# A change to a kernel

A Trainium2 kernel in raw Bass. Each change is traced through the code before it is run; then its result is given, and at the end why.

## The inputs

From the reference program:

~~~python
kernel_name = 'mk_adaln_attn_ffn_d1_seqx_r4_c9ca4f'
~~~

The reference program's inputs, by name, type and shape:

~~~text
x: float32 [4, 512, 512]
fside_BxSxS_0: float32 [4, 512, 512]
cond_512: float32 [4, 128]
L0_cond_w: float32 [512]
L0_cond_u: float32 [512]
L0_attn_ln1_g: float32 [512]
L0_attn_ln1_b: float32 [512]
L0_attn_ln2_g: float32 [512]
L0_attn_ln2_b: float32 [512]
L0_attn_tm_w: float32 [512]
L0_attn_tm_u: float32 [512]
L0_attn_tm_mu_r: float32 [512]
L0_attn_tm_mu_k: float32 [512]
L0_attn_tm_mu_v: float32 [512]
L0_attn_tm_Wr: float32 [512, 512]
L0_attn_tm_Wk: float32 [512, 512]
L0_attn_tm_Wv: float32 [512, 512]
L0_attn_tm_Wout: float32 [512, 512]
L0_attn_cm_mu_r: float32 [512]
L0_attn_cm_mu_k: float32 [512]
L0_attn_cm_Wr: float32 [512, 512]
L0_attn_cm_Wk: float32 [512, 512]
L0_attn_cm_Wv: float32 [512, 512]
L0_cond2_w: float32 [512]
L0_cond2_u: float32 [512]
L0_ffn_gate_w: float32 [32, 512]
L0_ffn_gate_bias: float32 [32]
L0_ffn_fc1_w: float32 [256, 512]
L0_ffn_fc2_w: float32 [512, 256]
L0_ffn_w1: float32 [32, 256, 256]
L0_ffn_w2: float32 [32, 256, 256]
L0_ffn_shared_up_w: float32 [1024, 512]
L0_ffn_shared_down_w: float32 [512, 1024]
~~~

## The kernel

This version passes the check below. Parts that the changes do not touch are left out, as marked.

~~~python
import math
from contextlib import ExitStack
import concourse.bass as bass
from concourse import mybir
F32 = mybir.dt.float32
ALU = mybir.AluOpType
ACT = mybir.ActivationFunctionType
AX = mybir.AxisListType
P = 128
VECTORS = ['cond_w', 'cond2_w', 'cond_u', 'cond2_u', 'tm_u', 'ln1_g', 'ln1_b', 'ln2_g', 'ln2_b',
           'mu_r', 'mu_k', 'mu_v', 'cm_mu_r', 'cm_mu_k']
SQUARES = ['Wr', 'Wk', 'Wv', 'Wout', 'cWr', 'cWk', 'cWv']
# ... lines 13 to 27 left out
def build(nc, A):
    B, C, T = A['xT'].shape
    K = C // P
    E = A['gateT'].shape[1]
    LAT = A['fc1T'].shape[1]
    KL = LAT // P
    INTER = A['w1T'].shape[2]
    KI = INTER // P
    SH = A['upT'].shape[1]
    KS = SH // P
    TT = T // P
    NT = B * TT
    G = 4
    EG = E // G
    TOPG, TOPK = 2, 8
    SLOT_BLOCKS = -(-((B * T * TOPK + E * (P - 1)) // P) // 4) * 4
    assert T == 512 and C == 512 and B == 4 and K == 4
    ROW = LAT + 24
    AT_W, AT_POS, AT_TOKEN = LAT, LAT + TOPK, LAT + 2 * TOPK
# ... lines 47 to 51 left out
    with ctx:
# ... lines 53 to 83 left out
        MIXES = ['mu_r', 'mu_k', 'mu_v', 'cm_mu_r', 'cm_mu_k']
        mix_columns = place(3, len(MIXES), K)
        MUG, RESTG, FIRSTB = (mix_columns[:, n] for n in range(3))
        XN = place(B, K, T)
        kept = top[0]
        W = {n: place(K, C) for n in SQUARES}
        H = place(K, T)
        MR, MK, MV = (place(K, T) for _ in range(3))
        NR, NK = (place(K, T) for _ in range(2))
        PROD = place(K, T)
        R2S = place(K, T)
        K2S = MK
        vec = R2S[:, 0, 0:len(VECTORS) * K].rearrange("p (v k) -> p v k", k=K)
        SIGS = place(2, T)
        SRt, SKt = SIGS[:, 0], SIGS[:, 1]
        XA = place(K, T)
        XF = place(K, T)
        RS, TMP = (place(T) for _ in range(2))
        decay, scratch32 = (TMP[:, n * 32:n * 32 + 2 * K * B].rearrange("p (w k b) -> p w k b", w=2, k=K) for n in range(2))
        def side(b, m):
            if isinstance(b, int) and b == B - 1:
                return XA[:, 2 + m] if m < 2 else SIGS[:, m - 2]
            if m < 2:
                return Q2[:, m]
            return XA[:, m - 2] if isinstance(b, int) and b == B - 2 else NK[:, m - 2]
        def side_made(b, m):
            if isinstance(b, int) and b >= B - 2:
                return 8 * (B - 1) + K * (b - B + 2) + m + 1
            return 8 * (b + 1) + ORDER.index((1, m)) + 1
        def xs_out(b, m):
            return XS[:, b, m] if isinstance(b, int) and b == B - 1 else side(b, m)
        at_keys = top[0]
        KV = place(2, T)
        EK, EV = (place(T) for _ in range(2))
        EU, EUV = (place(2, T) for _ in range(2))
        F = place(2, 2, T)
        INV = place(T)
        Q2 = place(2, T)
        ZROW = NR[:, 0, 0:ROW]
        ZEROS = 8
        RKV = ((0, 1, 2), (3, 4, 7))
        O_BANK = (0, 1, 3, 4)
        def mix_banks(b):
            if isinstance(b, int) and b == B - 1:
                return dict(k2=(3, 4, 0, 1), r2=(7, 2, 3, 4), v2=(0, 1, 7, 2))
            return dict(k2=(0, 1, 3, 4), r2=(2, 7, 0, 1), v2=(3, 4, 2, 7))
        def V(name, k):
            return vec[:, VECTORS.index(name), k:k + 1]
        DECAY = psum[:, 6, 0:2 * K * B].rearrange("p (w k b) -> p w k b", w=2, k=K)
        STAT = psum[:, 5, :]
        def dcol_of(table, it):
            return table[:, it['w'], it['k'], bass.ds(it['b'], 1)]
        def column(table, name, k):
            return table[:, MIXES.index(name), k:k + 1]
        def mixed(which):
            return (MIXES[:3], (MR, MK, MV)) if which == 1 else (MIXES[:2:-1], (NK, NR))
        def bank(n):
            return psum[:, n, :]
        S = {n: sem(n) for n in '''
            params_loaded ones_ready cond_summed cond_ready rest_ready log_exp columns_ready
            keys_clipped keys_exp bonus_exp ev_ready euv_ready fwd_done bwd_done den_ready num_ready inv_ready scaled_by_inv fin_done
            gates_ready
            k_loaded0 k_loaded1
            first_x_loaded xa_loaded sigx_ready y_tile
            z1_ready sq1_ready mean1_done var1_done rs1_ready norm1_ready own1_ready mix1_ready
            z2_ready sq2_ready mean2_done var2_done rs2_ready norm2_ready own2_ready mix2_ready mix_columns shifts_ready
            r_mm k_mm v_mm o_mm r2_mm k2_mm v2_mm
            r_evac k_evac v_evac o_evac r2_evac k2_evac k2_ready v2_evac
# ... lines 152 to 158 stand in the diff
            t1_mm xT_copied m1_mm h_relu h_ready t2_mm hT_copied m2_mm y_copied
            combined yT_mm yT_ready fc2_loaded fc2_mm out_ready out_stored0
            '''.split()}
        w_loaded = {n: sem("loaded_" + n) for n in SQUARES}
        xs_in = [sem(f"xs_in{b}") for b in range(B)]
        y_added = [sem(f"y_added{r}") for r in range(RING)]
        sums_loaded = [sem(f"sums_loaded{b}") for b in range(B)]
        def item(i, half, b, k, w, par):
            return dict(i=i, half=half, b=b, k=k, w=w, par=par, prev=None)
        first_items = [item(k, k // 2, 0, k, 0, k % 2) for k in range(K)]
        ORDER = [(1, 0)] + [(0, k) for k in range(K)] + [(1, k) for k in range(1, K)]
        def body_items(b):
            return [item(8 * b + j, 4 * b + j // 2, b - 1 if w else b + 1, k, w, j % 2)
                    for j, (w, k) in enumerate(ORDER)]
        second_items = [item(K + k, (K + k) // 2, 1, k, 0, k % 2) for k in range(K)]
        last_items = [item(8 * (B - 1) + j, 4 * (B - 1) + j // 2, B - 2 + j // K, j % K, 1, j % 2) for j in range(8)]
        def view(dram, b):
            return dram[b].rearrange("(k p) t -> p k t", p=P)
        NB = SLOT_BLOCKS
        NP = NB // 2
        top[0] = kept
        W1 = place(E, KL, INTER)
        top[0] = kept
        XS = place(B, K, T)
        UPW = place(K, SH)
        DOWNW = place(KS, C)
        assert top[0] == kept + E * KL * INTER
        region2 = top[0]
        W2 = place(E, KI, LAT)
        end2 = top[0]
        top[0] = region2
        place(8)
        FG = place(K, LAT + E)
        BIAS = place(E)
        SC = place(NT, E)
        assert top[0] <= region2 + K * T
        SB, SEL, EQ, PRE, RM, CW = (place(NT, E) for _ in range(6))
        M8 = place(NT * G, 8)
        GS, GM, OFF = (place(NT, G) for _ in range(3))
        RK, RE = (place(NT, G, G) for _ in range(2))
        LOWER = place(G, G)
        T8 = place(NT, 8)
        CNT, TOT = (place(NT) for _ in range(2))
        COL, INC = (place(E, NT) for _ in range(2))
        RM2 = place(E, NT)
        MANY = place(E, NT)
        NBK, ENDB, START = (place(E) for _ in range(3))
        EBL = place(NB, E)
        EQ3 = arena[:, top[0] - NB * E:top[0] - NB * E + NT * TOPK * E]\
            .rearrange("p (n j e) -> p n j e", n=NT, j=TOPK)
        EBF = place(NB)
        STRICT = place(P)
        JCOL = place(NT)
        ICOL = place(NB)
        assert top[0] <= end2, (top[0], end2)
        top[0] = kept
        YB = place(B, RING, TT, LAT)
        assert top[0] <= region2
        top[0] = region2
        YL = place(2, KL, T)
        YR = place(NT, LAT)
        YP = place(2, TT, LAT)
        assert top[0] <= end2
        top[0] = end2
        HS = place(KS, T)
        hs_end = top[0]
        assert top[0] <= at_keys
        top[0] = at_keys
        XLR = place(NT, ROW)
        rings_end = top[0]
        IDENT = place(P)
        POS = place(NT, TOPK)
        POSU = POS.bitcast(mybir.dt.uint32)
        TOKEN = place(NT)
        SLOT = place(NB)
        EB = place(NB)
        EBU = EB.bitcast(mybir.dt.uint32)
        DEST = place(NB)
        DESTU = DEST.bitcast(mybir.dt.uint32)
        WS = place(NB)
        EQW = place(2, 2, TOPK)
        FC2 = place(KL, C)
        after = top[0]
        top[0] = end2
        XTB = place(2, 2, KL, P)
        HB = place(2, 2, INTER)
        HTB = place(2, 2, KI, P)
        assert top[0] <= hs_end
        XGB = place(4, 2, ROW)
        YO = place(4, 2, LAT)
        assert top[0] <= rings_end
        top[0] = after
        def ld(sp, dst, name):
            return sp.dma_start(dst, A[name].rearrange("(k p) d -> p k d", p=P))
        def pair(dram, i):
            return dram[bass.ds(2 * i, 2)].rearrange("c p d -> p c d")
        def xg_load(sp, i, q, h):
            if not (isinstance(i, int) and i < 4):
                sp.wait_ge(S['t1_mm'], i - 3)
                sp.wait_ge(S['meta_ready'], i - 3)
                sp.sem_inc(S['sp_settled'], 1)
            sp.dma_start(XGB[:, q], pair(slots_in, i)).then_inc(S[f'xg_loaded{q}'], 16)
        def stored(b):
            return 16 * (2 * b + 3)
        def front_done(eng):
            for q in range(2):
                eng.wait_ge(S[f'xs_stored{q}'], stored(B - 2))
            eng.wait_ge(S['xs_ready'], 4 * B)
        def part2_early_sp(sp, bs):
            if 0 in bs:
                sp.wait_ge(S['v_mm'], 4 * B)
                ld(sp, FG[:, :, 0:LAT], 'fc1T').then_inc(S['fg_loaded'], 16)
                ld(sp, FG[:, :, LAT:], 'gateT').then_inc(S['fg_loaded'], 16)
                sp.dma_start(BIAS, A['bias'].partition_broadcast(P)).then_inc(S['bias_loaded'], 16)
            for q in range(2):
                sp.wait_ge(S[f'xs_stored{q}'], stored(bs[-1]))
            for b in bs:
                sp.dma_start(XS[:, b], view(xs_dram, b)).then_inc(xs_in[b], 16)
            if 0 not in bs:
                sp.wait_ge(S['r2_mm'], 4 * B)
                ld(sp, UPW, 'upT').then_inc(S['up_loaded'], 16)
        def part2_sp(sp):
            front_done(sp)
            ld(sp, DOWNW, 'downT').then_inc(S['down_loaded'], 16)
            w1 = A['w1T'].rearrange("e (k p) i -> p e k i", p=P)
            w2 = A['w2T'].rearrange("e (k p) i -> p e k i", p=P)
            quarter = E // 4
            def load_w1(n):
                sp.dma_start(W1[:, n * quarter:(n + 1) * quarter], w1[:, n * quarter:(n + 1) * quarter])\
                  .then_inc(S['w1_loaded'], 16)
            sp.wait_ge(S['routed'], 2)
            ld(sp, FC2, 'fc2T').then_inc(S['fc2_loaded'], 16)
            for e in range(0, E, quarter):
                sp.dma_start(W2[:, e:e + quarter], w2[:, e:e + quarter]).then_inc(S['w2_loaded'], 16)
            sp.wait_ge(S['up_mm'], KS * 2)
            load_w1(0)
# ... lines 295 to 303 stand in the diff
                for q in range(4):
                    xg_load(sp, 4 * h + q + 4, q, h)
            for r in range(RING):
                sp.wait_ge(y_added[r], 16 * (NB // RING))
            for b in range(B):
                for r in range(RING):
                    sp.dma_start(YB[:, b, r], sums[r][b * T:(b + 1) * T].rearrange("(n p) d -> p n d", p=P))\
                      .then_inc(sums_loaded[b], 16)
            for b in range(B):
                for m in range(K):
                    sp.wait_ge(S['out_ready'], 4 * b + m + 1)
                    sp.dma_start(view(A['out'], b)[:, m, :], XN[:, b, m]).then_inc(S['out_stored0'], 16)
            sp.wait_ge(S['out_stored0'], 16 * B * K)
        def part3_pool(pool):
            front_done(pool)
            pool.wait_ge(S['v2_mm'], 4 * B)
            pool.memset(IDENT, 0.0)
            pool.memset(STRICT, 1.0).then_inc(S['ident_ready'], 1)
            pool.wait_ge(S['ident_ready'], 1)
            pool.affine_select(out=IDENT, in_=IDENT, compare_op=ALU.not_equal, fill=1.0, base=0,
                               pattern=[[-1, P]], channel_multiplier=1)
            pool.affine_select(out=STRICT, in_=STRICT, compare_op=ALU.is_gt, fill=0.0, base=0,
                               pattern=[[1, P]], channel_multiplier=-1)
            pool.iota(JCOL, pattern=[[P, NT]], base=0, channel_multiplier=0, allow_small_or_imprecise_dtypes=True)
            pool.iota(TOKEN, pattern=[[P, NT]], base=0, channel_multiplier=1, allow_small_or_imprecise_dtypes=True)
            pool.iota(SLOT, pattern=[[P, NB]], base=1, channel_multiplier=1, allow_small_or_imprecise_dtypes=True)
            pool.iota(ICOL, pattern=[[1, NB]], base=0, channel_multiplier=0,
                      allow_small_or_imprecise_dtypes=True).then_inc(S['ident_ready'], 1)
            pool.wait_ge(S['routed'], 1)
            pool.wait_ge(S['rows_copied'], NT)
            for q in range(2):
                pool.wait_ge(S[f'slots_zeroed{q}'], 16 * ZEROS // 2)
            rows_in = slots_in.rearrange("i p d -> (i p) d")
            for n in range(NT):
# ... lines 338 to 347 stand in the diff
                pool.wait_ge(S['meta_ready'], i + 1)
                for c in range(2):
                    g = 2 * i + c
                    if g >= RING:
                        pool.wait_ge(y_added[g % RING], 16 * (g // RING))
# ... lines 353 to 358 stand in the diff
                b, tt = divmod(n, TT)
                if n == 0:
                    pe.wait_ge(S['fg_loaded'], 32)
                if tt == 0:
                    pe.wait_ge(*((xs_in[b], 16) if b < B - 1 else (S['xs_ready'], 4 * B)))
                if n == 8:
                    pe.wait_ge(S['v2_evac'], 4 * B)
                if 3 <= n < 8 or n >= 11:
                    pe.wait_ge(S['rows_copied'], n - 2)
                    pe.wait_ge(S['logits_copied'], n - 2)
                for k in range(K):
                    ins = pe.matmul(bank(FG_BANK[n])[:, 0:LAT + E], XS[:, b, k, tt * P:(tt + 1) * P], FG[:, k],
                                    start=(k == 0), stop=(k == K - 1))
                ins.then_inc(S['fg_mm'], 1)
        def logits(act, tiles):
            for n in tiles:
                act.wait_ge(S['fg_mm'], n + 1)
                act.activation(SC[:, n], bank(FG_BANK[n])[:, LAT:LAT + E], ACT.Copy).then_inc(S['logits_copied'], 1)
        def rows(dve, tiles):
            for n in tiles:
                dve.wait_ge(S['logits_copied'], n + 1)
                dve.tensor_copy(XLR[:, n, 0:LAT], bank(FG_BANK[n])[:, 0:LAT]).then_inc(S['rows_copied'], 1)
        def part2_pe(pe):
            def product(out, w, x, m, kt):
# ... lines 383 to 408 stand in the diff
                pe.wait_ge(S['ident_ready'], 2)
# ... lines 410 to 419 stand in the diff
                        for c in range(2)]
            def t1(i, q, h):
                pe.wait_ge(S[f'xg_loaded{q}'], 16 * h + 16)
                if not (isinstance(i, int) and i < 2):
                    pe.wait_ge(S['xT_copied'], i - 1)
                for c in range(2):
                    for k in range(KL):
                        ins = pe.transpose(bank(q % 2)[:, (c * KL + k) * P:(c * KL + k + 1) * P],
                                           XGB[:, q, c, k * P:(k + 1) * P], IDENT)
                ins.then_inc(S['t1_mm'], 1)
            def m1(i, q, h, e):
                pe.wait_ge(S['xT_copied'], i + 1)
                if not (isinstance(i, int) and i < 2):
                    pe.wait_ge(S['h_relu'], i - 1)
                for c in range(2):
                    for k in range(KL):
                        ins = pe.matmul(bank(2 + q % 2)[:, c * INTER:(c + 1) * INTER], XTB[:, q % 2, c, k],
                                        W1[:, bass.ds(e[c], 1), k].rearrange("p o i -> p (o i)"),
                                        start=(k == 0), stop=(k == KL - 1))
                ins.then_inc(S['m1_mm'], 1)
            def t2(i, q, h):
                pe.wait_ge(S['h_ready'], i + 1)
                if not (isinstance(i, int) and i < 2):
                    pe.wait_ge(S['hT_copied'], i - 1)
                for c in range(2):
                    for k in range(KI):
                        ins = pe.transpose(bank(4 + q % 2)[:, (c * KI + k) * P:(c * KI + k + 1) * P],
                                           HB[:, q % 2, c, k * P:(k + 1) * P], IDENT)
                ins.then_inc(S['t2_mm'], 1)
            def m2(i, q, h, e):
                pe.wait_ge(S['hT_copied'], i + 1)
                if not (isinstance(i, int) and i < 2):
                    pe.wait_ge(S['y_copied'], i - 1)
                for c in range(2):
                    for k in range(KI):
                        ins = pe.matmul(bank(6 + q % 2)[:, c * LAT:(c + 1) * LAT], HTB[:, q % 2, c, k],
                                        W2[:, bass.ds(e[c], 1), k].rearrange("p o i -> p (o i)"),
                                        start=(k == 0), stop=(k == KI - 1))
                ins.then_inc(S['m2_mm'], 1)
            def four(h, first, last):
                known = {}
                for q in range(4):
                    def at(f, d, *more):
                        f(4 * h + q + d, (q + d) % 4, h + (q + d) // 4, *more)
                    if not (last and q > 2):
                        known[q + 1] = experts(4 * h + q + 1)
                    if q < 2 and not (first and q == 0):
                        known[q - 1] = experts(4 * h + q - 1)
                    if not (last and q > 1):
                        at(t1, 2)
                    if not (last and q > 2):
                        at(m1, 1, known[q + 1])
# ... lines 472 to 478 stand in the diff
            pe.wait_ge(S['up_relu'], KS * B)
            t1(0, 0, 0)
            t1(1, 1, 0)
            m1(0, 0, 0, experts(0))
            four(0, True, False)
            with pe.Fori(1, NP // 4 - 1) as h:
                four(h, False, False)
            four(NP // 4 - 1, False, True)
            m2(NP - 1, 3, NP // 4 - 1, experts(NP - 1))
            def latent(b):
                pe.wait_ge(S['combined'], b + 1)
                if b >= 2:
                    pe.wait_ge(S['yT_ready'], KL * (b - 1))
                for k in range(KL):
                    for tt in range(TT):
                        ins = pe.transpose(bank(3 + 2 * (b % 2) + k)[:, tt * P:(tt + 1) * P],
                                           YR[:, b * TT + tt, k * P:(k + 1) * P], IDENT)
                    ins.then_inc(S['yT_mm'], 1)
            def fc2(b):
                pe.wait_ge(S['yT_ready'], KL * (b + 1))
                for m in range(K):
                    if b:
                        pe.wait_ge(S['out_ready'], 4 * (b - 1) + m + 1)
                    product(bank((7, 0, 1, 2)[m]), FC2, [YL[:, b % 2, k] for k in range(KL)], m, KL)\
                        .then_inc(S['fc2_mm'], 1)
            pe.wait_ge(S['y_copied'], NP)
            pe.wait_ge(S['fc2_loaded'], 16)
            for b in range(B):
                latent(b)
                fc2(b)
        def part2_act(act, step):
            logits(act, range(8, NT))
            front_done(act)
            act.wait_ge(S['logits_copied'], NT)
            act.activation(SC, SC, ACT.Sigmoid).then_inc(S['sig_ready'], 1)
            def shared(b):
# ... lines 515 to 523 stand in the diff
            shared(0)
            shared(1)
            shared(2)
            shared(3)
            def relu(i, q, h):
                act.wait_ge(S['m1_mm'], i + 1)
                if not (isinstance(i, int) and i < 2):
                    act.wait_ge(S['t2_mm'], i - 1)
                act.activation(HB[:, q % 2].rearrange("p c i -> p (c i)"), bank(2 + q % 2), ACT.Relu)\
                   .then_inc(S['h_relu'], 1)
            def hT(i, q, h):
                act.wait_ge(S['t2_mm'], i + 1)
                if not (isinstance(i, int) and i < 2):
                    act.wait_ge(S['m2_mm'], i - 1)
                act.activation(HTB[:, q % 2].rearrange("p c k s -> p (c k s)"), bank(4 + q % 2), ACT.Copy)\
                   .then_inc(S['hT_copied'], 1)
            def result(i, q, h):
                act.wait_ge(S['m2_mm'], i + 1)
                if not (isinstance(i, int) and i < 4):
                    for c in range(2):
                        act.wait_ge(y_added[(2 * q + c) % RING], 32 * h + 16 * (q // 2) - 16)
                act.activation(YO[:, q].rearrange("p c d -> p (c d)"), bank(6 + q % 2), ACT.Copy)\
                   .then_inc(S['y_copied'], 1)
            def four(h, first, last):
                for q in range(4):
                    if not (last and q > 2):
                        relu(4 * h + q + 1, (q + 1) % 4, h + (q + 1) // 4)
                    hT(4 * h + q, q, h)
                    if not (first and q == 0):
                        result(4 * h + q - 1, (q + 3) % 4, h - (q == 0))
            relu(0, 0, 0)
            four(0, True, False)
            four(1, False, False)
            with act.Fori(2, NP // 4 - 1) as h:
                four(h, False, False)
            four(NP // 4 - 1, False, True)
            result(NP - 1, 3, NP // 4 - 1)
            for b in range(B):
                for k in range(KL):
                    act.wait_ge(S['yT_mm'], KL * b + k + 1)
                    if k == 0 and b >= 2:
                        act.wait_ge(S['fc2_mm'], 4 * (b - 1))
                    act.activation(YL[:, b % 2, k], bank(3 + 2 * (b % 2) + k), ACT.Copy).then_inc(S['yT_ready'], 1)
        def part2_dve(dve, step):
            def did(ins):
                step.did(ins)
                step.wait()
            rows(dve, range(8, NT))
            front_done(dve)
            dve.memset(XLR[:, :, LAT:ROW], 0.0)
            dve.memset(LOWER, 0.0)
            dve.memset(RM, 1.0)
            dve.memset(MANY, 1.0)
            did(dve.memset(RM2, 1.0))
            for g in range(1, G):
                dve.memset(LOWER[:, g, 0:g], 1.0)
            dve.memset(RM2[:, :, 0], 0.0)
            did(dve.memset(RM[:, :, 0], 0.0))
            dve.wait_ge(S['sig_ready'], 1)
            dve.wait_ge(S['bias_loaded'], 16)
            bias = BIAS.rearrange("p (o e) -> p o e", o=1).to_broadcast([P, NT, E])
            did(dve.tensor_tensor(SB, SC, bias, ALU.add))
            groups = SB.rearrange("p n (g e) -> p (n g) e", g=G)
            for j in range(NT * G):
                ins = dve.max(M8[:, j], groups[:, j])
            did(ins)
            did(dve.tensor_tensor(GS.rearrange("p n g -> p (n g)"), M8[:, :, 0], M8[:, :, 1], ALU.add))
            own = GS.rearrange("p n (g o) -> p n g o", o=1).to_broadcast([P, NT, G, G])
# ... lines 592 to 606 left out
            eighth = T8[:, :, TOPK - 1:TOPK].to_broadcast([P, NT, E])
# ... lines 608 to 612 left out
            did(dve.tensor_scalar(CNT, CNT, -1.0, float(TOPK), ALU.mult, ALU.add))
            over = lambda v: v.rearrange("p (n o) -> p n o", o=1).to_broadcast([P, NT, E])
# ... lines 615 to 622 left out
            did(dve.tensor_scalar(COL, bank(6).rearrange("p (n e) -> p e n", n=NT), float(C), None, ALU.mult))
            did(dve.tensor_tensor_scan(flat(INC), flat(RM2), flat(COL), 0.0, ALU.mult, ALU.add))
            total = INC[:, :, NT - 1:NT].to_broadcast([P, E, NT])
            ramp = JCOL.rearrange("p (o j) -> p o j", o=1).to_broadcast([P, E, NT])
# ... lines 627 to 633 left out
            did(dve.tensor_tensor(INC, INC, START.rearrange("p (e o) -> p e o", o=1).to_broadcast([P, E, NT]), ALU.add))
            did(dve.tensor_tensor(SB, bank(5).rearrange("p (n e) -> p n e", n=NT), INC.rearrange("p e n -> p n e"), ALU.add))
            did(dve.tensor_tensor(SB, SB, SEL, ALU.mult))
            PLACES = XLR[:, :, AT_POS:AT_POS + TOPK]
# ... lines 638 to 646 left out
            def weigh(g):
                of = slice(TT * g, TT * (g + 1))
                slot_rows = SB[:, of].rearrange("p n (o e) -> p n o e", o=1).to_broadcast([P, TT, TOPK, E])
                eight = PLACES[:, of].rearrange("p n (j o) -> p n j o", o=1).to_broadcast([P, TT, TOPK, E])
                shares = CW[:, of].rearrange("p n (o e) -> p n o e", o=1).to_broadcast([P, TT, TOPK, E])
                did(dve.tensor_tensor(EQ3[:, of], slot_rows, eight, ALU.is_equal))
                did(dve.tensor_tensor(EQ3[:, of], EQ3[:, of], shares, ALU.mult))
                dve.tensor_reduce(XLR[:, of, AT_W:AT_W + TOPK], EQ3[:, of], AX.X, ALU.add).then_inc(S['weighed'], 1)
# ... lines 655 to 661 left out
            ends = ENDB.rearrange("p (o e) -> p o e", o=1).to_broadcast([P, NB, E])
            dve.wait_ge(S['weighed'], NT // TT)
            did(dve.tensor_tensor(EBL, ends, ICOL.rearrange("p (i o) -> p i o", o=1).to_broadcast([P, NB, E]), ALU.is_le))
            down_tile(dve, 0, 3)
            did(dve.tensor_reduce(EBF, EBL, AX.X, ALU.add))
            dve.tensor_scalar(EBU, EBF, float(E - 1), None, ALU.min).then_inc(S['routed'], 1)
            down(dve, 1)
            down(dve, 2)
            down(dve, 3)
            def xT(i, q, h):
                dve.wait_ge(S['t1_mm'], i + 1)
                if not (isinstance(i, int) and i < 2):
                    dve.wait_ge(S['m1_mm'], i - 1)
                dve.tensor_copy(XTB[:, q % 2].rearrange("p c k s -> p (c k s)"), bank(q % 2)).then_inc(S['xT_copied'], 1)
            def meta(i, q):
                mine = bass.ds(2 * i, 2)
                places = SLOT[:, mine].rearrange("p (c o) -> p c o", o=1).to_broadcast([P, 2, TOPK])
                step.did(dve.tensor_tensor(EQW[:, q % 2], XGB[:, q, :, AT_POS:AT_POS + TOPK], places, ALU.is_equal))
                dve.tensor_copy(DESTU[:, mine].rearrange("p (c o) -> p c o", o=1), XGB[:, q, :, AT_TOKEN:AT_TOKEN + 1])
                step.wait()
                step.did(dve.tensor_tensor(EQW[:, q % 2], EQW[:, q % 2], XGB[:, q, :, AT_W:AT_W + TOPK], ALU.mult))
                step.wait()
                dve.tensor_reduce(WS[:, mine], EQW[:, q % 2], AX.X, ALU.add).then_inc(S['meta_ready'], 1)
            def hidden(i, q, h):
                dve.wait_ge(S['h_relu'], i + 1)
                dve.wait_ge(S['meta_ready'], i + 1)
                for c in range(2):
                    ins = dve.scalar_tensor_tensor(HB[:, q % 2, c], HB[:, q % 2, c], WS[:, bass.ds(2 * i + c, 1)],
                                                   HB[:, q % 2, c], ALU.mult, ALU.mult)
                ins.then_inc(S['h_ready'], 1)
            def four(h, last):
                for q in range(4):
                    if not (last and q > 1):
                        xT(4 * h + q + 2, (q + 2) % 4, h + (q + 2) // 4)
                        meta(4 * h + q + 2, (q + 2) % 4)
                    if not (last and q > 2):
                        hidden(4 * h + q + 1, (q + 1) % 4, h + (q + 1) // 4)
            xT(0, 0, 0)
            meta(0, 0)
            xT(1, 1, 0)
            meta(1, 1)
            hidden(0, 0, 0)
            four(0, False)
            at, one = step.base + step.n, 2 * 4
            with dve.Fori(1, NP // 4 - 1) as h:
                step.rebase(at + one * (h - 1))
                four(h, False)
                assert step.n == one, step.n
            step.rebase(at + one * (NP // 4 - 2))
            four(NP // 4 - 1, True)
            def combine(b):
                whole = YR[:, b * TT:(b + 1) * TT]
                dve.wait_ge(sums_loaded[b], 16 * RING)
                step.did(dve.tensor_tensor(whole, YB[:, b, 0], YB[:, b, 1], ALU.add))
                step.did(dve.tensor_tensor(YP[:, b % 2], YB[:, b, 2], YB[:, b, 3], ALU.add))
                step.wait()
                dve.tensor_tensor(whole, whole, YP[:, b % 2], ALU.add).then_inc(S['combined'], 1)
            def out(b):
                for m in range(K):
                    dve.wait_ge(S['fc2_mm'], 4 * b + m + 1)
                    dve.tensor_tensor(XN[:, b, m], XN[:, b, m], bank((7, 0, 1, 2)[m]), ALU.add).then_inc(S['out_ready'], 1)
            combine(0)
            combine(1)
            out(0)
            combine(2)
            out(1)
            combine(3)
            out(2)
            out(3)
# ... lines 731 to 737 stand in the diff
        block = ctx.enter_context(nc.Block())
        @block.sync
        def _(sp):
            for q in range(2):
                sp.sem_inc(S[f'xs_stored{q}'], 16)
            sp.dma_start(vec, A['vectors'].rearrange("p (v k) -> p v k", k=K)).then_inc(S['params_loaded'], 16)
            sp.dma_start(condT, A['condT']).then_inc(S['params_loaded'], 16)
            def settle():
                sp.sem_inc(S['sp_settled'], 1)
            def load_key(it):
                par = it['par']
                if not (isinstance(it['i'], int) and it['i'] < 2):
                    sp.wait_ge(S['euv_ready'], it['i'] - 1)
                settle()
                sp.dma_start(KV[:, par], view(A['fT'], it['b'])[:, it['k'], :]).then_inc(S[f'k_loaded{par}'], 16)
            def load_x(b):
                if not (isinstance(b, int) and b == 1):
                    sp.wait_ge(S['y_tile'], 4 * b)
                settle()
                sp.dma_start(XA, view(A['xT'], b)).then_inc(S['xa_loaded'], 16)
            def load_x_again(b):
                sp.dma_start(XF, view(A['xT'], b)).then_inc(S['xf_loaded'], 16)
            def store_xs(b, m):
                sp.wait_ge(S['xs_ready'], 4 * b + m + 1)
                settle()
                sp.dma_start(view(xs_dram, b)[:, m, :], side(b, m)).then_inc(S[f'xs_stored{m % 2}'], 16)
            def final(b):
                for m in range(K):
                    store_xs(b, m)
            def zero_slots(z):
                per = SLOT_BLOCKS // ZEROS
                if z == 0:
                    sp.wait_ge(S['zero_ready'], 2)
                sp.dma_start(slots_in[z * per:(z + 1) * per].rearrange("i p d -> p i d"),
                             ZROW.rearrange("p (o d) -> p o d", o=1).to_broadcast([P, per, ROW]))\
                  .then_inc(S[f'slots_zeroed{z % 2}'], 16)
            def zero_sums(r):
                sp.dma_start(sums[r].rearrange("(i p) d -> p i d", p=P),
                             ZROW[:, 0:LAT].rearrange("p (o d) -> p o d", o=1).to_broadcast([P, NT + 1, LAT]))\
                  .then_inc(S['sums_zeroed'], 16)
            def iteration(b, prev, nxt, items, following):
                for n, it in enumerate(items):
                    nx = items[n + 1] if n + 1 < len(items) else following
                    if nx is not None:
                        load_key(nx)
                    if prev and n == 0:
                        load_x_again(b - 1)
                    if not prev:
                        zero_slots(2 * n)
                        zero_slots(2 * n + 1)
                        zero_sums(n)
                    if nxt and n == 1:
                        load_x(b + 1)
                if not nxt:
                    sp.wait_ge(S['x_summed'], K * (B - 1))
                    load_x_again(b)
                    part2_early_sp(sp, range(B - 2))
                if prev:
                    final(b - 1)
            for it in first_items[:2]:
                load_key(it)
            for n in SQUARES[:3]:
                sp.dma_start(W[n], A[n].rearrange("(k p) d -> p k d", p=P)).then_inc(w_loaded[n], 16)
            for it in first_items[2:]:
                load_key(it)
            load_key(second_items[0])
            sp.dma_start(XF, view(A['xT'], 0)).then_inc(S['first_x_loaded'], 16)
            for n in SQUARES[3:]:
# ... lines 806 to 813 left out
        def _(pool):
# ... lines 815 to 844 left out
            def add_x(b, m):
# ... lines 846 to 848 left out
                whole = XN[:, bass.ds(b, 1), m].rearrange("p o t -> p (o t)")
# ... lines 850 to 863 left out
        def _(act):
# ... lines 865 to 871 left out
            act.activation(tf, bank(7)[:, 0:B], ACT.Sigmoid).then_inc(S['cond_ready'], 1)
# ... lines 873 to 888 left out
            def gates(b, m):
                act.wait_ge(S['gates_ready'], 4 * b + m)
                act.wait_ge(S['r_mm'], 4 * b + m + 1)
                act.activation(SRt, bank(RKV[m % 2][0]), ACT.Sigmoid).then_inc(S['r_evac'], 1)
                act.wait_ge(S['k_mm'], 4 * b + m + 1)
                act.activation(SKt, bank(RKV[m % 2][1]), ACT.Sigmoid, bias=tmu[:, m:m + 1]).then_inc(S['k_evac'], 1)
# ... lines 895 to 932 left out
            def receptance2(b, m):
                act.wait_ge(S['r2_mm'], 4 * b + m + 1)
                act.activation(R2S[:, m], bank(mix_banks(b)['r2'][m]), ACT.Sigmoid).then_inc(S['r2_evac'], 1)
            def key2(b, m):
                act.wait_ge(S['k2_mm'], 4 * b + m + 1)
                act.activation(K2S[:, m], bank(mix_banks(b)['k2'][m]), ACT.Relu).then_inc(S['k2_evac'], 1)
# ... lines 939 to 941 left out
            def sig_new(b):
                for m in range(K):
# ... lines 944 to 946 left out
                    act.activation((TMP, RS)[m % 2], XN[:, bass.ds(b, 1), m].rearrange("p o t -> p (o t)"), ACT.Sigmoid).then_inc(S['xnew_sig'], 1)
# ... lines 948 to 1037 left out
        def _(dve):
# ... lines 1039 to 1086 left out
            def xn(b, m):
                return XN[:, bass.ds(b, 1), m].rearrange("p o t -> p (o t)")
            def xn_all(b):
                return XN[:, bass.ds(b, 1)].rearrange("p o k t -> p (o k) t")
# ... lines 1091 to 1141 left out
            def slot(it, between=lambda: None):
# ... lines 1143 to 1149 left out
                between()
# ... lines 1151 to 1153 left out
            def product(b, m):
                dve.wait_ge(S['gates_ready'], 4 * b + m + 1)
                dve.wait_ge(S['v_mm'], 4 * b + m + 1)
                dve.tensor_tensor(PROD[:, m], PROD[:, m], bank(RKV[m % 2][2]), ALU.mult).then_inc(S['v_evac'], 1)
# ... lines 1158 to 1166 left out
            def residual(b, m):
                dve.wait_ge(S['o_mm'], 4 * b + m + 1)
                dve.tensor_tensor(xn(b, m), xn(b, m), bank(O_BANK[m]), ALU.add).then_inc(S['o_evac'], 1)
# ... lines 1170 to 1186 left out
            def mixes(which, b, between=lambda n: None):
                names, outs = mixed(which)
                for n, (name, out) in enumerate(zip(names, outs)):
# ... lines 1190 to 1196 left out
                    between(n)
            def final_a(b, m):
                dve.wait_ge(S['v2_mm'], 4 * b + m + 1)
                dve.wait_ge(S['r2_evac'], 4 * b + m + 1)
                dve.tensor_tensor(R2S[:, m], R2S[:, m], bank(mix_banks(b)['v2'][m]), ALU.mult).then_inc(S['v2_evac'], 1)
# ... lines 1202 to 1221 left out
            def iteration(b, nxt):
                items = chain(body_items(b) if nxt else last_items, body_items(b + 1)[0] if nxt else None)
                slot(items[0])
                product(b, 0)
                normalise(2, b - 1)
                slot(items[1])
                product(b, 1)
                mixes(2, b - 1)
                product(b, 2)
                product(b, 3)
# ... lines 1232 to 1270 left out
            product(0, 0)
            slot(items[1])
            slot(items[2])
            product(0, 1)
            slot(items[3])
            fin(items[3])
            product(0, 2)
            product(0, 3)
# ... lines 1279 to 1303 left out
        def _(pe):
            def product(out, w, x, m, kt, done):
                for k in range(kt):
                    ins = pe.matmul(out, w[:, k, m * P:(m + 1) * P], x[:, k], start=(k == 0), stop=(k == kt - 1))
                ins.then_inc(done, 1)
            pe.wait_ge(S['ones_ready'], 1)
            pe.wait_ge(S['params_loaded'], 32)
            pe.matmul(bank(7)[:, 0:B], ones, condT, start=True, stop=True).then_inc(S['cond_summed'], 1)
            pe.wait_ge(S['ones_ready'], 2)
            def xn(b):
                return XN[:, bass.ds(b, 1)].rearrange("p o k t -> p (o k) t")
# ... lines 1315 to 1329 left out
            def rkv(b, m, between=lambda: None):
                later = not (isinstance(b, int) and b == 0)
                for n, (name, src, done, evac) in enumerate((('Wr', MR, 'r_mm', 'r_evac'), ('Wk', MK, 'k_mm', 'k_evac'),
# ... lines 1333 to 1339 left out
                    product(bank(RKV[m % 2][n]), W[name], src, m, K, S[done])
                    if n == 0:
                        between()
            def o_proj(b, between=lambda: None):
# ... lines 1344 to 1346 left out
                for m in range(K):
# ... lines 1348 to 1352 left out
                    product(bank(O_BANK[m]), W['Wout'], PROD, m, K, S['o_mm'])
                    if m == 1:
                        between()
            def k2(b):
# ... lines 1357 to 1361 left out
                for m in range(K):
                    if last and m == 2:
                        pe.wait_ge(S['rows_copied'], 8)
                        pe.wait_ge(S['logits_copied'], 8)
                    if not last:
                        pe.wait_ge(S['k_evac'], 4 * b + (7 if m < 2 else 8))
                    product(bank(mix_banks(b)['k2'][m]), W['cWk'], NK, m, K, S['k2_mm'])
            def r2(b):
                pe.wait_ge(S['mix2_ready'], 2 * b + 2)
                for m in range(K):
                    if m >= 2:
                        pe.wait_ge(S['k2_evac'], 4 * b + m - 1)
                    elif not (isinstance(b, int) and b == B - 1):
                        pe.wait_ge(S['v_evac'], 4 * b + 7 + m)
                    product(bank(mix_banks(b)['r2'][m]), W['cWr'], NR, m, K, S['r2_mm'])
            def v2(b, m):
# ... lines 1378 to 1381 left out
                product(bank(mix_banks(b)['v2'][m]), W['cWv'], K2S, m, K, S['v2_mm'])
# ... lines 1383 to 1446 left out
~~~

## The check

Each version is built for the chip and then run in the instruction-level simulator with its race detector on. The run must end, and the outputs must be finite and agree with the reference within bounds. A version can fail by a data race, a semaphore race, a deadlock, NaN or inf, wrong values, a read of memory that it has not written, or a refusal by the build. The simulator fills memory that was never written with NaN and refuses most reads of bytes that still belong to an earlier tile. The race detector takes semaphore waits and drains, with what follows from them, as order. Queue order serves between TensorE's matmuls and transposes, except in the row-tile case below; on another engine it does not order a compute instruction's write after an earlier compute instruction's read, whatever the distance. It also counts as data races, when nothing orders them, two engines on one PSUM bank and 32-partition quadrant, reads included; two matmuls from different row tiles of one tiling mode into one bank and quadrant; and two Pool instructions in which different Q7 cores both read or both write the same 16 partitions, the cores being counted from each operand's start partition. A wait on an engine's compute instruction covers its earlier compute instructions. Most reads of SBUF or PSUM bytes last written under another tensor's name are refused, padding included.

## Change 1, to the kernel above

~~~diff
--- before.py
+++ after.py
@@ -152,7 +152,7 @@
             xf_loaded x_summed
             xnew_ready xnew_sig xs_ready xs_stored0 xs_stored1
             dve_step act_step sp_settled
-            up_loaded down_loaded fg_loaded bias_loaded fg_mm logits_copied rows_copied sig_ready
+            up_loaded down_loaded down_step fg_loaded bias_loaded fg_mm logits_copied rows_copied sig_ready
             selected ranked routed ident_ready slots_zeroed0 slots_zeroed1 sums_zeroed zero_ready scattered
             weighed up_mm up_relu up_ready down_mm down_evac w1_loaded w2_loaded
             xg_loaded0 xg_loaded1 xg_loaded2 xg_loaded3 meta_ready
@@ -295,9 +295,13 @@
             sp.wait_ge(S['up_mm'], KS * B)
             load_w1(1)
             load_w1(2)
+            for k in range(0, KS, 2):
+                if k + 2 < KS:
+                    sp.wait_ge(S['down_step'], (KS - 1) * (B - 1) + k + 2)
+                else:
+                    sp.wait_ge(S['down_mm'], K * B)
+                sp.dma_start(W1[:, E - KS + k:E - KS + k + 2], w1[:, E - KS + k:E - KS + k + 2]).then_inc(S['w1_loaded'], 16)
             sp.wait_ge(S['scattered'], 16 * NT * TOPK)
-            sp.wait_ge(S['down_mm'], K * B)
-            load_w1(3)
             for i in range(4):
                 xg_load(sp, i, i, 0)
             with sp.Fori(0, NP // 4 - 1) as h:
@@ -338,10 +342,12 @@
                 if n % TT == 0:
                     pool.wait_ge(S['weighed'], n // TT + 1)
                 for j in range(TOPK):
+                    g = (n * TOPK + j) // 4
+                    if j % 4 == 0:
+                        pool.wait_ge(S['up_mm'], 5 + 3 * g // 4)
                     pool.indirect_dma_start(rows_in, bass.IndirectOffsetOnAxis(ap=POSU[:, n, j:j + 1], axis=0),
                                             XLR[:, n], None).then_inc(S['scattered'], 16)
-                if n % 2:
-                    pool.wait_ge(S['scattered'], 16 * TOPK * (n + 1))
+            pool.wait_ge(S['scattered'], 16 * TOPK * NT)
             pool.wait_ge(S['sums_zeroed'], 16 * RING)
             for i in range(NP):
                 pool.wait_ge(S['y_copied'], i + 1)
@@ -353,6 +359,7 @@
                     pool.indirect_dma_start(sums[g % RING], bass.IndirectOffsetOnAxis(ap=DESTU[:, g:g + 1], axis=0),
                                             YO[:, i % 4, c], None, compute_op=ALU.add)\
                         .then_inc(y_added[g % RING], 16)
+        DOWN_BANK = (2, 3, 4, 7)
         FG_BANK = [n % 3 if n < 8 else 5 + n % 3 for n in range(NT)]
         def fg_tiles(pe, tiles):
             for n in tiles:
@@ -383,26 +390,29 @@
                 for k in range(kt):
                     ins = pe.matmul(out, w[:, k, m * P:(m + 1) * P], x[k], start=(k == 0), stop=(k == kt - 1))
                 return ins
-            def shared(b, between=lambda: None, after=KS - 1):
-                if b == 0:
+            def up(n):
+                b, m = divmod(n, KS)
+                if n == 0:
                     pe.wait_ge(S['up_loaded'], 16)
-                if b < B - 1:
+                if m == 0 and b < B - 1:
                     pe.wait_ge(xs_in[b], 16)
-                for m in range(KS):
-                    n = KS * b + m
-                    if n >= 3:
-                        pe.wait_ge(S['up_relu'], n - 2)
-                    product(bank(n % 3), UPW, [XS[:, b, k] for k in range(K)], m, K).then_inc(S['up_mm'], 1)
-                    if m == after:
-                        between()
-                pe.wait_ge(S['up_ready'], KS // 2 * (b + 1))
-                if b == 0:
+                if n >= 2:
+                    pe.wait_ge(S['up_relu'], n - 1)
+                product(bank(n % 2), UPW, [XS[:, b, k] for k in range(K)], m, K).then_inc(S['up_mm'], 1)
+            def down(n):
+                b, k = divmod(n, KS)
+                pe.wait_ge(S['up_ready'], n // 2 + 1)
+                if n == 0:
                     pe.wait_ge(S['down_loaded'], 16)
                 for m in range(K):
-                    n = K * b + m
-                    if n >= 2:
-                        pe.wait_ge(S['down_evac'], n - 1)
-                    product(bank(3 + n % 2), DOWNW, [HS[:, k] for k in range(KS)], m, KS).then_inc(S['down_mm'], 1)
+                    if k == 0 and b:
+                        pe.wait_ge(S['down_evac'], K * (b - 1) + m + 1)
+                    ins = pe.matmul(bank(DOWN_BANK[m]), DOWNW[:, k, m * P:(m + 1) * P], HS[:, k],
+                                    start=(k == 0), stop=(k == KS - 1))
+                    if k == KS - 1:
+                        ins.then_inc(S['down_mm'], 1)
+                if k < KS - 1:
+                    ins.then_inc(S['down_step'], 1)
             fg_tiles(pe, range(8, NT))
             def ranks():
                 pe.wait_ge(S['selected'], 1)
@@ -410,10 +420,15 @@
                 pe.matmul(bank(5), STRICT, SEL.rearrange("p n e -> p (n e)"), start=True, stop=True)
                 pe.matmul(bank(6), ones, SEL.rearrange("p n e -> p (n e)"), start=True, stop=True)\
                   .then_inc(S['ranked'], 1)
-            shared(0, ranks, 5)
-            shared(1)
-            shared(2)
-            shared(3)
+            for n in range(KS * B + 2):
+                if n < KS * B:
+                    up(n)
+                if n == 2:
+                    pe.wait_ge(S['rows_copied'], NT)
+                if n >= 2:
+                    down(n - 2)
+                if n == 3:
+                    ranks()
             def experts(i):
                 return [nc.values_load(EBU[0:1, bass.ds(2 * i + c, 1)], engines=(mybir.EngineType.PE,), min_val=0,
                                        max_val=E - 1, skip_runtime_bounds_check_because="the routing caps it")
@@ -472,7 +487,7 @@
                     at(t2, 0)
                     if not (first and q == 0):
                         at(m2, -1, known[q - 1])
-            pe.wait_ge(S['w1_loaded'], 64)
+            pe.wait_ge(S['w1_loaded'], 16 * (3 + KS // 2))
             pe.wait_ge(S['w2_loaded'], 64)
             pe.wait_ge(S['routed'], 2)
             pe.wait_ge(S['down_evac'], K * B)
@@ -515,9 +530,11 @@
                 for m in range(KS):
                     n = KS * b + m
                     act.wait_ge(S['up_mm'], n + 1)
-                    if m == 0 and b:
+                    if b and m < KS - 1:
+                        act.wait_ge(S['down_step'], (KS - 1) * (b - 1) + m + 1)
+                    elif b:
                         act.wait_ge(S['down_mm'], K * b)
-                    act.activation(HS[:, m], bank(n % 3), ACT.Relu).then_inc(S['up_relu'], 1)
+                    act.activation(HS[:, m], bank(n % 2), ACT.Relu).then_inc(S['up_relu'], 1)
                     if m % 2:
                         act.wait_ge(S['up_relu'], n + 1)
                         act.activation(HS[:, m - 1:m + 1], HS[:, m - 1:m + 1], ACT.Square).then_inc(S['up_ready'], 1)
@@ -731,7 +748,7 @@
         def down_tile(dve, b, m):
             n = K * b + m
             dve.wait_ge(S['down_mm'], n + 1)
-            dve.tensor_tensor(XN[:, b, m], XN[:, b, m], bank(3 + n % 2), ALU.add).then_inc(S['down_evac'], 1)
+            dve.tensor_tensor(XN[:, b, m], XN[:, b, m], bank(DOWN_BANK[m]), ALU.add).then_inc(S['down_evac'], 1)
         def down(dve, b):
             for m in range(K):
                 down_tile(dve, b, m)
~~~

### Trace

1. The diff, hunk by hunk.
- The semaphore list gains `down_step`.
- SP: `load_w1(3)` becomes loads of two experts each into `W1[:, E-KS+k : E-KS+k+2]`. They are gated by `down_step`, the last by `down_mm`, and stand before the `scattered` wait.
- Pool: the throttle on `scattered` every second tile goes. An `up_mm` wait comes every four scatters, and one full `scattered` wait follows the loop.
- `DOWN_BANK = (2, 3, 4, 7)`.
- PE: `shared` splits into `up(n)` on banks 0 and 1 and `down(n)`, which handles one k for all four m. They are skewed by two, with `ranks` at n == 3.
- PE: the `w1_loaded` target becomes `16 * (3 + KS // 2)`.
- ACT: the waits before writing `HS[:, m]` and its source bank change.
- DVE: `down_tile` reads `DOWN_BANK[m]`.

2. Sizes. `bank(5).rearrange("p (n e) -> ...", n=NT)` with NT = 16 fills 512 columns, so E = 32. Relu copies a whole bank into 2*INTER, so INTER = 256, and `XTB` likewise gives KL = 2. The assertion `top[0] == kept + E*KL*INTER` gives 16384 = 8192 + 1024*KS, so KS = 8. An expert of `W1` is 512 floats. `XS` lies under experts 0-15, `UPW` under 16-23 and `DOWNW` under 24-31, with `DOWNW[:, k]` exactly under expert 24+k.

3. Do the two-expert loads overwrite `DOWNW` too soon? `down(n)` increments `down_step` once for k < 7, so 7 times per b. With b = 3, matmuls through k+1 are done at 21 + k + 2. SP waits `(KS-1)*(B-1)+k+2`: 23, 25, 27 for k = 0, 2, 4. For k = 6 it waits `down_mm` 16, the last group of the last b. The increment sits on the last m's matmul and covers the earlier ones. The loads cover experts 24-31. `w1_loaded` reaches 3*16 + 4*16 = 112, and PE waits 16*7 = 112. The old load of these bytes is ordered by `down_loaded`. Closed.

4. Up banks. `up(n)` writes bank n%2 after `up_relu` n-1, which means relu(n-2) is done. For n = 2 that is 1, for n = 17 it is 16, for n = 31 it is 30. ACT reads `bank(n % 2)` after `up_mm` n+1. The first uses, up(0) and up(1), have no such wait. Banks 0 and 1 last held fg tiles 6 and 7, then k2 and v2 of the last b. k2 waits for `rows_copied` 8 and `logits_copied` 8 before bank 0, and `fg_tiles` waits `v2_evac` 4*B at n == 8. Free.

5. Down banks. Is bank 7 still being read as an fg tile when down(0) writes it? `FG_BANK` is 7 for n = 8, 11, 14. PE waits `rows_copied` NT before down(0), and each row copy waits `logits_copied` n+1, so both readers are done. Banks 2, 3 and 4 were used by r2 and v2, and `final_a` waits `r2_evac` before raising `v2_evac`, so they are free too. For b >= 1, k = 0 waits `down_evac` 4(b-1)+m+1, exactly tile (b-1, m): 1 for n = 8, m = 0, and 12 for b = 3, m = 3. DVE reads tile (b, m) after `down_mm` 4b+m+1, when PE may write another m's bank but not this one. Each bank holds one open group and has its own `start`. The Trainium skill's PSUM page makes a `start` clear a zero region of one bank only, so the up matmuls between do not break the sums.

6. `ranks` writes banks 5 and 6 at n = 3. No up or down touches them. `selected` comes after the fg tiles were copied out, and t2/m2 reuse the banks only after `routed` 2 and `down_evac` 16. Neither bank is shared with an active reader.

7. `HS` reuse. ACT writes `HS[:, m]` for b >= 1 after `down_step` 7(b-1)+m+1. For b = 1, m = 0 that is 1, i.e. down(0); for b = 2, m = 3 it is 11, i.e. down(11), as 7 come from b = 0 and 4 from k = 0..3. For m = 7, `down_mm` 4b is the end of b-1. Could the in-place Square race a matmul? It touches the pair m-1, m, and `down(n)` waits `up_ready` n//2+1, so it reads neither before the Square. The old Square's write is ordered through `up_ready`, down and `down_step`.

8. Deadlock on PE against ACT. At PE trip i, up(i) needs relu(i-2), which needs down(i-10), issued at trip i-8. down(i-2) for even i needs relu(i-1), whose up was the previous trip and whose down(i-9) is older. Trips 32 and 33 run only down(30) and down(31), needing `up_ready` 16 = 32/2. No cycle.

9. Deadlock with DVE. PE stands in `ranks` at trip 3 having finished only down(0) and down(1), so `down_mm` is 0. If a left-out DVE line had a down tile before `selected` it would hang. The old order also ran `ranks` (after m = 5 of b = 0) before any down matmul, so such a line would have hung then as well; the placement stays consistent with these lines. `ident_ready` and `sig_ready` come from Pool and ACT without needing PE beyond fg. `down_tile(dve, 0, 3)` needs `down_mm` 4, from down(7) at trip 9, before down(8) needs `down_evac`. SP waits `routed` 2, after `DOWNW` is already requested. Closes.

10. Pool. g runs 0 to 31 and `5 + 3 * g // 4` runs 5 to 28, at most 32 increments of `up_mm`. PE reaches those without Pool, since its only Pool dependency, `ident_ready`, is raised earlier. The last scatter can therefore issue.

11. Removed throttle. Did `scattered` every two tiles order anything else? Sixteen scatters from two tiles were already mutually unordered, to distinct slots; more in flight add the same kind of access. `XLR[:, n]` and `POSU` are not rewritten until SP has waited `16 * NT * TOPK` = 2048 and loaded `XGB`. `YO` writes follow `m2_mm`, which follows those loads. All waits on `scattered` now ask for the full count, so partial completions cannot satisfy them. What remains is descriptor room: 128 scatters of 128 rows are paced by `up_mm` and `weighed`. The Trainium skill's hang page lists too many descriptors for the Pool queue's carveout as a cause of hangs but gives no in-flight limit for separate DMAs, and the printed rules do not show the simulator enforcing one. A residual risk, not a shown fault.

12. `XGB` overlays the tail of `HS` and beyond. The old `down_mm` 16 wait before `xg_load` survives as the k = 6 branch on the same queue. `XTB`, `HB` and `HTB` writes follow t1 or m1, which PE issues after all downs. The expert loop's banks 0 and 1 wait `up_relu` 32, and 2, 3, 4, 7 wait `down_evac` 16. Ordered.

13. Operands: `DOWNW[:, k, m*P:(m+1)*P]` is [128,128] and `HS[:, k]` is [128,512], one full bank out. They are the same slices as the old product, in the same k order, so values are unchanged. One semaphore more leaves the listed names under the 256 on the core, of which some are reserved.

14. No fault is found. The riskiest new access is the DMA into `W1` experts 24-31 while PE still accumulates from `DOWNW`, closed by `sp.wait_ge(S['down_step'], (KS - 1) * (B - 1) + k + 2)` and the `down_mm` branch. Next is bank 7 in down(0), closed by `pe.wait_ge(S['rows_copied'], NT)`. The doubts left are the unthrottled scatters and left-out DVE lines. The forecast is a pass.

Verdict before the run: it passes the check (chance of passing: 88 in 100).

### Result

The version passed the check.

## Why change 1 passed

A near version failed with a semaphore race:

~~~text
SemaphoreRace: SP (I-290) waits for semaphore $171 down_step >= 30, which can be met by PE (I-6209) (incremented it to 30) and also by PE (I-6220) (incremented it to 32): on hardware the wait may pass after either.
~~~

From that version to this one:

~~~diff
--- before.py
+++ after.py
@@ -297,5 +297,8 @@
             load_w1(2)
             for k in range(0, KS, 2):
-                sp.wait_ge(S['down_step'], KS * (B - 1) + k + 2)
+                if k + 2 < KS:
+                    sp.wait_ge(S['down_step'], (KS - 1) * (B - 1) + k + 2)
+                else:
+                    sp.wait_ge(S['down_mm'], K * B)
                 sp.dma_start(W1[:, E - KS + k:E - KS + k + 2], w1[:, E - KS + k:E - KS + k + 2]).then_inc(S['w1_loaded'], 16)
             sp.wait_ge(S['scattered'], 16 * NT * TOPK)
@@ -407,10 +410,7 @@
                     ins = pe.matmul(bank(DOWN_BANK[m]), DOWNW[:, k, m * P:(m + 1) * P], HS[:, k],
                                     start=(k == 0), stop=(k == KS - 1))
-                    if k == KS - 1 and m < K - 1:
+                    if k == KS - 1:
                         ins.then_inc(S['down_mm'], 1)
-                if k == KS - 1:
-                    ins.then_inc(S['down_mm'], 1)
-                    pe.sem_inc(S['down_step'], 1)
-                else:
+                if k < KS - 1:
                     ins.then_inc(S['down_step'], 1)
             fg_tiles(pe, range(8, NT))
@@ -531,6 +531,8 @@
                     n = KS * b + m
                     act.wait_ge(S['up_mm'], n + 1)
-                    if b:
-                        act.wait_ge(S['down_step'], n - KS + 1)
+                    if b and m < KS - 1:
+                        act.wait_ge(S['down_step'], (KS - 1) * (b - 1) + m + 1)
+                    elif b:
+                        act.wait_ge(S['down_mm'], K * b)
                     act.activation(HS[:, m], bank(n % 2), ACT.Relu).then_inc(S['up_relu'], 1)
                     if m % 2:
~~~

The change is most fragile where SP overwrites `DOWNW` while PE still reads it, gated by `down_step`. In this version every increment of `down_step` rides on a matmul: `if k < KS - 1:` / `ins.then_inc(S['down_step'], 1)`. Matmuls complete in program order, so each value has one meaning: 23, 25 and 27 for the first three loads. The eighth k uses `down_mm`, also matmul-attached, and SP waits for 16.

The near version ended each group with `pe.sem_inc(S['down_step'], 1)`. The Trainium skill's PSUM page says the sequencer waits only for earlier instructions to be dispatched, so such an increment can land before matmuls in flight complete. SP's wait there was `KS * (B - 1) + k + 2`, which is 30 at k = 4.

The message's increment to 30 (I-6209) is down(29)'s last matmul. The increment to 32 (I-6220) is likely down(31)'s `sem_inc`: two waits, eight matmuls and the increment make exactly eleven instructions. If it lands early, the count may reach 30 without down(29), and the load could overwrite `DOWNW[:, 5]` under a running matmul. The message shows the ambiguous wait; the overwrite itself was not run.

The trace in hindsight. The forecast was right. Step 3 decided it: the counts 23, 25, 27 and `down_mm` 16 recount, and it placed the increment on the last m's matmul. Step 7 does the same for the `HS` waits, 1 and 11. The trace did not ask whether a sequencer increment could mix with matmul increments; its quoted placement closes that anyway. Step 9 rested on left-out DVE lines; the pass settles that nothing deadlocks in the simulator. Step 11 left descriptor room for 128 unthrottled scatters open; the pass shows the simulator does not object and leaves the chip undecided.

To carry over. When a change adds a TensorE progress semaphore with waits at intermediate counts, check that every increment is attached to a matmul, or is ordered after the wait or after the increments that the wait counts; a standalone `pe.sem_inc` on the same semaphore with neither order can be counted before matmuls still in flight.
